# A change to a kernel

A Trainium2 kernel in raw Bass for eight cores. Each change is traced through the code before it is run; then its result is given, and at the end why.

## The inputs

From the reference program:

~~~python
kernel_name = 'mk_adaln_d1_jaxref_r8_9c6698'
~~~

The reference program's inputs, by name, type and shape, before any split over the cores:

~~~text
L0_attn_x: float32 [8, 1024, 128]
L0_attn_W_qk: float32 [128, 1024]
L0_attn_b_qk: float32 [1024]
L0_attn_W_v: float32 [128, 512]
L0_attn_b_v: float32 [512]
L0_attn_W_out: float32 [512, 128]
L0_attn_b_out: float32 [128]
L0_attn_ln_gamma: float32 [128]
L0_attn_ln_beta: float32 [128]
L0_ffn_W_lin: float32 [128, 128]
L0_ffn_b_lin: float32 [128]
L0_ffn_gate_w: float32 [8, 128]
L0_ffn_left: float32 [8, 128, 4]
L0_ffn_right: float32 [8, 4, 128]
L0_c: float32 [8, 128]
L0_wmod: float32 [128, 768]
~~~

## The kernel

This version passes the check below. Parts that the changes do not touch are left out, as marked.

~~~python
from contextlib import ExitStack
import concourse.bass as bass
from concourse import mybir
ALU = mybir.AluOpType
ACT = mybir.ActivationFunctionType
AX = mybir.AxisListType.X
F32 = mybir.dt.float32
F32R = mybir.dt.float32r
U32 = mybir.dt.uint32
I32 = mybir.dt.int32
P = 128
BANK = 512
N_CORES = 8
LN_EPS = 1e-5
RSQRT2 = 2 ** -0.5
GATE_FLOOR = 0.25
RSQRT_BITS = float(0x5F3759DF)
RSQRT_UNIT = 0.7235409043083311
RSQRT_FACTORS = [(-0.6537130386005559, 0.8935266390693527), (-3.069275774888926, 2.7565011067560543)]
STAGES = 8
def wait(eng, sem, value):
    if value > 0:
        eng.wait_ge(sem, value)
class Steps:
    def __init__(self, eng, sem):
        self.eng, self.sem, self.n = eng, sem, 0
    def did(self, instruction):
        self.n += 1
        return instruction.then_inc(self.sem, 1)
    def settle(self, n=None):
        self.eng.wait_ge(self.sem, self.n if n is None else n)
def build_adaln(nc, x, w_qk, b_qk, w_v, b_v, w_out, vectors, w_fused, right, c_col, wmod, out):
    S, D = x.shape
    H, DH = 8, w_v.shape[1] // 8
    E, R, _ = right.shape
    PAIRS = H // 2
    HALVES = S // BANK
    JT = S // P
    IT = BANK // P
    ER = E * R
    MODS = wmod.shape[1] // D
    SCALE = DH ** -0.5
    FW = D + E + ER
    SA, CA, GA, SB, CB, GB = range(MODS)
    UNITS = [(0, 0), (0, 1)] + [(p, 0) for p in range(1, PAIRS)] + [(p, 1) for p in range(1, PAIRS)]
    NU = len(UNITS)
    LAST = NU - 1
    STEPS = NU * JT
    GROUPS = STEPS // 2
    FINISHED = [max(n for n, (_, half) in enumerate(UNITS) if half == q) for q in range(HALVES)]
    FIRST = [min(n for n, (_, half) in enumerate(UNITS) if half == q) for q in range(HALVES)]
    LEAD = JT + 3
    RING = 8
    POOL_LAST = JT - 3
# ... lines 55 to 62 stand in the diff
            return ctx.enter_context(nc.sbuf_tensor(name, shape, dt))
        def sem(name):
            return ctx.enter_context(nc.semaphore(name))
        psum = ctx.enter_context(nc.psum_tensor("psum", [P, 8, BANK], F32))
        ps_rows, ps_rows2 = psum[:, 0:2, :], psum[:, 4:6, :]
        ps_o, ps_misc = psum[:, 6, :], psum[:, 7, :]
# ... lines 69 to 79 stand in the diff
            return psum[:, (2 if j < IT else 6) + j % 2, :]
        def qk_bank(p, k):
            return psum[:, 4 + k, :] if p == 0 else psum[:, 6 + k, :] if (p, k) in LATER[:EARLY] else ps_misc
        def rows_banks(r):
            return ps_rows2 if r < LEAD and r % 2 == 1 else ps_rows
# ... lines 85 to 90 stand in the diff
            return slice(q * IT, (q + 1) * IT)
        x_sb = sb("x_sb", [P, JT, D])
        xn = sb("xn", [P, JT, D])
        h_hi, h_lo = sb("h_hi", [P, S], F32R), sb("h_lo", [P, S], F32R)
# ... lines 95 to 116 left out
        ident = sb("ident", [P, P])
# ... lines 118 to 125 left out
        N_COLS = 5
        cols = sb("cols", [P, N_COLS])
        bc = sb("bc", [P, N_COLS, D])
        wf, wfb = sb("wf", [P, FW]), sb("wfb", [P, FW])
        right_bd, rightb = sb("right_bd", [P, IT, D]), sb("rightb", [P, IT, D])
        iota_u = sb("iota_u", [P, IT, E], U32)
        res = sb("res", [P, JT, D])
# ... lines 133 to 139 stand in the diff
            def __init__(self, name, tiles):
                self.st = sb(f"{name}_st", [P, tiles, 6])
                self.mv = sb(f"{name}_mv", [P, tiles, 2])
                self.ve, self.rt, self.rs = (sb(f"{name}_{n}", [P, tiles]) for n in ("ve", "rt", "rs"))
                self.tiles, self.last = tiles, 0
        norm_x = Norm("norm_x", JT)
        norm_y = [Norm(f"norm_y{q}", IT) for q in range(HALVES)]
        norm_2 = [Norm(f"norm_2{q}", IT) for q in range(HALVES)]
# ... lines 148 to 163 left out
        ff = [FeedForward(q) for q in range(HALVES)]
        def over_tiles(ap, n=IT):
            return ap.unsqueeze(1).broadcast_to([P, n, ap.shape[-1]])
# ... lines 167 to 172 left out
        ident_made, minus_made, rows_zeroed, right_zeroed, pool_own, bc_used = (
            sem(n) for n in ("ident_made", "minus_made", "rows_zeroed", "right_zeroed", "pool_own", "bc_used"))
        w_hi_made, w_lo_made, v_mm, v_made = (sem(n) for n in ("w_hi_made", "w_lo_made", "v_mm", "v_made"))
        silu_exp, silu_made, mod_mm, mod_made, cols_made, bc_turned, bc_made, res_made = (sem(n) for n in (
            "silu_exp", "silu_made", "mod_mm", "mod_made", "cols_made", "bc_turned", "bc_made", "res_made"))
        xn1st_made, xn2nd_made, x_scaled, x_turned, h_made, h_hi_made, ybias_mm, ybias_made = (
            sem(n) for n in ("xn1st_made", "xn2nd_made", "x_scaled", "x_turned", "h_made", "h_hi_made", "ybias_mm", "ybias_made"))
        h_lo_made = [sem(f"h_lo_made{q}") for q in range(HALVES)]
        first_hi_made = [sem(f"first_hi_made{k}") for k in range(4)]
        full_made, first_lo_made, qk_mm, hi_made, lo_made = (sem(n) for n in ("full_made", "first_lo_made", "qk_mm", "hi_made", "lo_made"))
        first_m_made = [sem(f"first_m_made{i}") for i in range(2)]
        m_landed = [sem(f"m_landed{i}") for i in range(2)]
        rows_mm, rows_max, mx_made, max_turned, mT_made = (sem(n) for n in (
            "rows_mm", "rows_max", "mx_made", "max_turned", "mT_made"))
        cols_mm, exp_done, weighed, summed, late_summed = (sem(n) for n in (
            "cols_mm", "exp_done", "weighed", "summed", "late_summed"))
        den_mm, den_copied, rden_made, o_copied, o_made, out_mm, y_added, dve_own = (sem(n) for n in (
            "den_mm", "den_copied", "rden_made", "o_copied", "o_made", "out_mm", "y_added", "dve_own"))
        y_rest_made, shift_mm, y_turned, x2_made, x2b_made, xn2_made, h2_turned, h2_made, fused_mm, fused_read = (sem(n) for n in (
            "y_rest_made", "shift_mm", "y_turned", "x2_made", "x2b_made", "xn2_made", "h2_turned", "h2_made", "fused_mm", "fused_read"))
        logits_made, router_exp_made, tw_made, tw_turned, twT_made, lora_mm, part_made, out_made, stored = (sem(n) for n in (
            "logits_made", "router_exp_made", "tw_made", "tw_turned", "twT_made", "lora_mm", "part_made", "out_made", "stored"))
        x_tiles = x.rearrange("(p t) d -> p t d", p=P)
        out_tiles = out.rearrange("(p t) d -> p t d", p=P)
        W_PARTS = [slice(0, 2 * P), slice(H * P, W), slice(2 * P, H * P)]
        def head_rows(head):
            return slice(head * DH, (head + 1) * DH)
        def bias(p, k):
            return (bias_k, bias_q)[k % 2][:, p:p + 1]
# ... lines 202 to 205 left out
        def weights(w, p, k):
            at = (2 * p + k % 2) * P
            return w[:, at:at + P]
        def stage_pairs(engine, at, landed):
            to, of = (w[:, at].rearrange("p (g n) -> p g n", n=2 * P) for w in (w_stage, w_qk))
            for here, there, n in ((0, DH, P), (P, 0, DH), (P + DH, 3 * DH, DH)):
                engine.dma_start(to[:, :, here:here + n], of[:, :, there:there + n]).then_inc(landed, 16)
# ... lines 213 to 223 left out
        def _(sp):
            sp.dma_start(x_sb[:, tiles_at(0), :], x_tiles[:, tiles_at(0), :]).then_inc(x_landed[0], 16)
            sp.dma_start(x_sb[:, tiles_at(1), :], x_tiles[:, tiles_at(1), :]).then_inc(x_landed[1], 16)
            sp.dma_start(wmod_sb[:], wmod).then_inc(wmod_landed, 16)
            sp.dma_start(w_stage[:, W_PARTS[1]], w_v).then_inc(wv_landed, 16)
            sp.dma_start(wo_sb[:], w_out.rearrange("(g p) n -> p g n", p=P)).then_inc(wo_landed, 16)
            sp.dma_start(bv_sb[:], b_v).then_inc(wo_landed, 16)
            sp.dma_start(vecs[:], vectors).then_inc(vecs_landed, 16)
            stage_pairs(sp, W_PARTS[2], wrest_landed)
            sp.dma_start(wf[:], w_fused).then_inc(wf_landed, 16)
            sp.wait_ge(right_zeroed, 1)
            for k in range(IT):
                sp.dma_start(right_bd[k * ER:(k + 1) * ER, k, :], right.rearrange("e r o -> (e r) o")).then_inc(right_landed, 16)
            def maxima(n):
                wait(sp, mT_made, n)
                wait(sp, cols_mm, (n - 1) * JT)
                wait(sp, rows_zeroed, 2)
                for head in range(2):
                    sp.dma_start(m_rows[n % 2][head * DH:head * DH + 1, :].rearrange("o (t n) -> o t n", n=P).bitcast(F32),
                                 mT[n % 2][head * IT:(head + 1) * IT, :].bitcast(F32)).then_inc(m_landed[n % 2], 16)
            def store(q):
                for i in range(2):
                    wait(sp, out_made, 1 if q == 0 else 3 + i * 2)
                    at = slice(q * IT + i * 2, q * IT + i * 2 + 2)
                    sp.dma_start(out_tiles[:, at, :], ff[q].x2b[:, i * 2:i * 2 + 2, :]).then_inc(stored, 16)
            for n in range(1, NU):
                maxima(n)
            for q in range(HALVES):
                store(q)
            sp.wait_ge(stored, 16 * 2 * HALVES)
        @block.gpsimd
        def _(pool):
            G = nc.gpsimd
            own = Steps(pool, pool_own)
            own.did(G.memset(ident[:], 0.0))
# ... lines 259 to 263 left out
            for head in range(2):
                G.memset(minus[head * DH:head * DH + 1, :].bitcast(F32), -1.0).then_inc(minus_made, 1)
# ... lines 266 to 269 left out
            def weights_low(i):
                at = W_PARTS[i]
# ... lines 272 to 295 left out
            def residual(i):
                q, part = divmod(i, 3)
                at = tiles_at(q)
                if part == 0:
                    wait(pool, bc_made, 2)
                    wait(pool, xn1st_made if q == 0 else xn2nd_made, IT)
                    own.did(G.tensor_tensor(res[:, at, :], xn[:, at, :], over_tiles(bc[:, 1, :]), ALU.mult))
                elif part == 1:
                    own.settle()
                    own.did(G.tensor_tensor(res[:, at, :], res[:, at, :], x_sb[:, at, :], ALU.add))
                else:
                    own.settle()
                    G.tensor_tensor(res[:, at, :], res[:, at, :], over_tiles(bc[:, 2, :]), ALU.add).then_inc(res_made, 1)
            def add_bias(q):
                wait(pool, x2_made, (q + 1) * IT)
                wait(pool, bc_used, 2)
                G.tensor_tensor(ff[q].x2b, ff[q].x2, over_tiles(bc[:, 4, :]), ALU.add).then_inc(x2b_made, 1)
            def sum_step(n, t):
# ... lines 314 to 319 left out
                so_far = probs[n * JT % RING][:] if t == 1 else total
                G.tensor_tensor(total, so_far, probs[(n * JT + t) % RING][:], ALU.add).then_inc(summed, 1)
            for n in range(NU):
                if n >= 2:
# ... lines 324 to 334 stand in the diff
            act.dma_start(cT[:], c_col).then_inc(c_landed, 16)
            stage_pairs(act, W_PARTS[0], wqk_landed)
            for to, of, first in ((bias_k, 1, 0), (bias_k, 0, 1), (bias_q, 0, 0), (bias_q, 1, 1)):
                act.dma_start(to[head_rows(first), :], b_qk[head_rows(of), first::2], allow_slow_non_contiguous=True).then_inc(bias_landed, 16)
            act.wait_ge(c_landed, 16)
            A.activation(sig[:], cT[:], ACT.Exp, scale=-1.0).then_inc(silu_exp, 1)
            def split_w(i):
                A.copy(w_hi[:, W_PARTS[i]], w_stage[:, W_PARTS[i]]).then_inc(w_hi_made, 1)
            def h_high(q):
                wait(act, x_turned, q + 1)
                wait(act, mod_made, 1)
                A.activation(h_hi[:, tokens_at(q)], x_banks[0][q], ACT.Identity, scale=modT[:, CA:CA + 1], bias=modT[:, SA:SA + 1]).then_inc(h_hi_made, 1)
            def first_high(k):
                wait(act, qk_mm, qk_at(0, k))
                A.activation(high(0, k), qk_bank(0, k), ACT.Identity, bias=bias(0, k)).then_inc(first_hi_made[k], 1)
# ... lines 350 to 355 left out
            def make_high(i):
                p, k = LATER[i]
                wait(act, qk_mm, qk_at(p, k))
                A.activation(high(p, k), qk_bank(p, k), ACT.Identity, bias=bias(p, k)).then_inc(hi_made, 1)
            def v_copy(j):
                wait(act, v_mm, j + 1)
                A.copy(v[:, j, :], v_bank(j)).then_inc(v_made, 1)
            def factors_copy(i):
                wait(act, bc_turned, i + 1)
                some = slice(0, IT) if i == 0 else slice(IT, N_COLS)
                A.copy(bc[:, some, :], as_tiles(ps_misc[:, 0:(some.stop - some.start) * D])).then_inc(bc_made, 1)
            def o_copy(n):
                wait(act, weighed, (n + 1) * JT)
                wait(act, o_made, n)
                A.copy(o_sb[:], ps_o).then_inc(o_copied, 1)
            def den_copy(n):
                wait(act, den_mm, n + 1)
# ... lines 373 to 380 stand in the diff
            def weighted_copy(q):
                wait(act, tw_turned, q + 1)
                A.copy(ff[q].twT, tw_bank).then_inc(twT_made, 1)
            def exp_step(j):
# ... lines 385 to 387 left out
                elif j >= 4:
                    wait(act, first_lo_made, min(2 * (j - 3), 4 + EARLY))
                wait(act, cols_mm, j + 1)
                A.activation(probs[j % RING][:], scores(j).rearrange("p k n -> p (k n)"), ACT.Exp, scale=SCALE).then_inc(exp_done, 1)
# ... lines 392 to 417 left out
            A.copy(m_rows[0][0:1, :], first_max[0:1, :]).then_inc(first_m_made[0], 1)
            for g in range(GROUPS):
                n, part = divmod(g, IT)
# ... lines 421 to 424 left out
                        v_copy(j)
                if n >= 1 and part == 0:
                    o_copy(n - 1)
# ... lines 428 to 438 stand in the diff
                wait(act, lora_mm, 2)
                wait(act, fused_read, IT)
# ... lines 441 to 454 stand in the diff
        def _(dve):
            V = nc.vector
            own = Steps(dve, dve_own)
# ... lines 458 to 463 stand in the diff
                    for k in range(norm.tiles):
                        own.did(V.bn_aggr(norm.mv[:, k, :], norm.st[:, k, :]))
                elif stage == 1:
                    own.did(V.tensor_scalar(norm.ve[:], norm.mv[:, :, 1], LN_EPS, None, ALU.add))
                elif stage == 2:
                    own.did(V.tensor_scalar(norm.rs[:].bitcast(I32), norm.ve[:].bitcast(I32), -0.5, RSQRT_BITS, ALU.mult, ALU.add))
                elif stage == 3:
                    own.did(V.tensor_tensor(norm.rt[:], norm.rs[:], norm.rs[:], ALU.mult))
                elif stage == 4:
                    own.did(V.scalar_tensor_tensor(out=norm.rt[:], in0=norm.rt[:], scalar=RSQRT_UNIT, in1=norm.ve[:], op0=ALU.mult, op1=ALU.mult))
                elif stage == 5:
                    for factor, (a, _) in zip((norm.ve, norm.rt), RSQRT_FACTORS):
                        own.did(V.scalar_tensor_tensor(out=factor[:], in0=norm.rt[:], scalar=a, in1=norm.rt[:], op0=ALU.add, op1=ALU.mult))
                else:
                    factor, (_, b) = ((norm.ve, norm.rt)[stage - 6], RSQRT_FACTORS[stage - 6])
                    own.did(V.scalar_tensor_tensor(out=norm.rs[:], in0=factor[:], scalar=b, in1=norm.rs[:], op0=ALU.add, op1=ALU.mult))
                norm.last = own.n
# ... lines 481 to 509 left out
            def gates(stage):
                mods, gate, col = ([tile[:, m:m + 1] for m in range(n)] for tile, n in ((modT, MODS), (gate_t, 2), (cols, N_COLS)))
                own.settle()
                if stage == 0:
                    own.did(V.tensor_scalar(mods[CB], mods[CB], 1.0, None, ALU.add))
                    for i, m in enumerate((GA, GB)):
                        own.did(V.tensor_scalar(gate[i], mods[m], -1.0, None, ALU.mult))
                if stage == 1:
                    for i, m in enumerate((GA, GB)):
                        own.did(V.tensor_tensor(gate[i], gate[i], mods[m], ALU.max))
                        own.did(V.tensor_scalar(mods[m], mods[m], 0.0, 2.0, ALU.is_ge, ALU.mult))
                if stage == 2:
                    for i, m in enumerate((GA, GB)):
                        own.did(V.tensor_scalar(gate[i], gate[i], GATE_FLOOR, None, ALU.max))
                        own.did(V.tensor_scalar(mods[m], mods[m], -1.0, None, ALU.add))
                if stage == 3:
                    for i, m in enumerate((GA, GB)):
                        own.did(V.tensor_tensor(mods[m], mods[m], gate[i], ALU.mult))
                if stage == 4:
                    own.did(V.tensor_scalar(col[0], mods[GA], vecs[:, 1:2], RSQRT2, ALU.mult, ALU.mult))
                    own.did(V.scalar_tensor_tensor(out=col[1], in0=mods[GA], scalar=RSQRT2, in1=mods[CA], op0=ALU.mult, op1=ALU.mult))
                    own.did(V.scalar_tensor_tensor(out=col[2], in0=mods[SA], scalar=vecs[:, 2:3], in1=mods[GA], op0=ALU.add, op1=ALU.mult))
                    own.did(V.tensor_copy(col[3], mods[GB]))
                    own.did(V.tensor_scalar(col[4], mods[GB], vecs[:, 3:4], None, ALU.mult))
                if stage == 5:
                    V.tensor_scalar(col[2], col[2], RSQRT2, None, ALU.mult).then_inc(cols_made, 1)
# ... lines 536 to 568 left out
            def reciprocal(n, i):
# ... lines 570 to 572 left out
                at = slice(i * P, (i + 1) * P)
# ... lines 574 to 579 left out
            def add_y(n):
                half = UNITS[n][1]
                y = y_acc[:, tokens_at(half)]
                wait(dve, out_mm, n + 1)
                wait(dve, y_added, n)
                if n == FIRST[half]:
                    V.tensor_scalar(y, ps_misc, y_bias[:], None, ALU.add).then_inc(y_added, 1)
                else:
                    V.tensor_tensor(y, ps_misc, y, ALU.add).then_inc(y_added, 1)
            def late_sum(t, at):
                j, total = LAST * JT + t, prob_sum[LAST % 2]
                wait(dve, exp_done, j + 1)
                wait(dve, *sums_before(j - 1))
                V.tensor_tensor(total[:, at], total[:, at], probs[j % RING][:, at], ALU.add).then_inc(late_summed, 1)
            def late_y(k, head):
                y, i = ff[1].yn[:, k, :], 2 * k + head
                if head == 0 and k == 0:
                    wait(dve, out_mm, NU)
# ... lines 598 to 644 stand in the diff
                own.settle()
                for k in range(IT):
                    own.did(V.max(c.top[:, k, :], c.lt[:, k, 0:E]))
                own.settle()
                V.tensor_tensor(c.lg, c.lt[:, :, 0:E], c.top[:, :, 0:1].broadcast_to([P, IT, E]), ALU.subtract).then_inc(logits_made, 1)
            def route(q):
                c = ff[q]
                for k in range(IT):
                    own.did(V.max_index(c.topi[:, k, :], c.top[:, k, :], c.lt[:, k, 0:E]))
                own.settle()
                own.did(V.tensor_tensor(c.sel0, iota_u[:], c.topi[:, :, 0:1].broadcast_to([P, IT, E]), ALU.is_equal))
                own.did(V.tensor_tensor(c.sel1, iota_u[:], c.topi[:, :, 1:2].broadcast_to([P, IT, E]), ALU.is_equal))
                own.settle()
                own.did(V.tensor_tensor(c.sel0, c.sel0, c.sel1, ALU.add))
                own.settle()
                wait(dve, router_exp_made, q + 1)
                own.did(V.tensor_tensor(c.sel0, c.sel0, c.ex, ALU.mult))
                chosen = own.n
                own.did(V.tensor_reduce(c.rsm, c.ex, AX, ALU.add))
                own.settle(chosen)
                V.tensor_tensor(c.tw.rearrange("p (t e r) -> p t e r", t=IT, r=R), c.lt[:, :, E:E + ER].rearrange("p t (e r) -> p t e r", r=R),
                                c.sel0.unsqueeze(3).broadcast_to([P, IT, E, R]), ALU.mult).then_inc(tw_made, 1)
            def read_rest(q):
                own.settle()
                own.did(V.reciprocal(ff[q].rrs, ff[q].rsm))
                for t in range(IT):
                    read_linear(q, t)
# ... lines 672 to 700 left out
            for g in range(GROUPS):
                n, part = divmod(g, IT)
# ... lines 703 to 706 left out
                if g - 1 in BETWEEN:
                    make_low(BETWEEN[g - 1])
                if 1 <= n < LAST and part in (1, 3):
                    reciprocal(n - 1, part - 1)
                if 2 * g + 1 + LEAD < STEPS:
                    row_max(2 * g + 1 + LEAD)
                if 2 <= n < LAST and part == 2:
                    add_y(n - 2)
                if n < LAST and part == 2:
# ... lines 716 to 724 stand in the diff
                if (n, part) == (LAST - 1, 3):
                    for k in range(IT):
                        y_moments(0, k)
                    y_norm(0)
                if (n, part) == (LAST, 0):
                    x2_norm(0)
                    for k in range(IT):
                        reciprocal(LAST - 1, k)
# ... lines 733 to 746 stand in the diff
            marks = []
            for i in range(IT + 2):
                if i < IT:
                    late_y(i, 0)
                    marks.append([own.n])
                if 1 <= i <= IT:
                    own.settle(marks[i - 1][0])
                    late_y(i - 1, 1)
                    marks[i - 1].append(own.n)
# ... lines 756 to 765 stand in the diff
            route(1)
            read_rest(1)
            for i in range(2):
                output(i)
        @block.tensor
        def _(pe):
            T = nc.tensor
            def x_turn(q):
                for k in range(IT):
                    wait(pe, xn1st_made if q == 0 else xn2nd_made, k + 1)
                    for banks in x_banks:
                        mm = T.transpose(banks[q][:, k * P:(k + 1) * P], xn[:, q * IT + k, :], ident[:])
                mm.then_inc(x_turned, 1)
# ... lines 779 to 790 left out
            def v_product(j):
                bank, at, toks = v_bank(j), W_PARTS[1], slice(j * P, (j + 1) * P)
# ... lines 793 to 802 left out
            def rows(r):
                n, i = row_at(r)
                pair, half = UNITS[n]
                q0, keys = half * BANK + i // 2 * P, tokens_at(i % 2)
                if i == 0:
                    high_there(pair, 0)
                    high_there(pair, 2 * half + 1)
                if i == 1:
                    high_there(pair, 2)
                wait(pe, rows_max, r - 1 if r < LEAD else r)
                for head in range(2):
                    at = head_rows(head)
                    mm = T.matmul(rows_banks(r)[:, head, :], q_hi[at, pair, q0:q0 + P], k_hi[at, pair, keys], start=True, stop=True)
                mm.then_inc(rows_mm, 1)
# ... lines 817 to 819 left out
            def turn_first_max():
                wait(pe, mx_made, 1)
                for i in range(2 * IT):
                    row = i // IT * DH
                    mm = T.matmul(first_max[row:row + 1, i % IT * P:(i % IT + 1) * P], mx[:, i:i + 1], ident[:], start=True, stop=True)
                mm.then_inc(max_turned, 1)
            def columns(j):
# ... lines 827 to 835 left out
                for i, (k_part, q_part) in enumerate(((k_hi, q_hi), (k_hi, q_lo), (k_lo, q_hi))):
                    for head in range(2):
                        at = head_rows(head)
# ... lines 839 to 845 left out
                for head in range(2):
                    at = head_rows(head)
                    mm = T.matmul(banks[:, head, :], minus[at, :], m_rows[n % 2][at, :], start=False, stop=True)
                mm.then_inc(cols_mm, 1)
            def weigh(j):
# ... lines 851 to 854 left out
                for head in range(2):
                    h = 2 * UNITS[n][0] + head
                    mm = T.matmul(ps_o[head * DH:(head + 1) * DH, :], v[:, t, h * DH:(h + 1) * DH],
                                  probs[j % RING][:, head * BANK:(head + 1) * BANK], start=(t == 0), stop=(t == JT - 1))
                mm.then_inc(weighed, 1)
            def denominators(n):
                wait(pe, *sums_before(n * JT + JT - 1))
                for head in range(2):
                    mm = T.matmul(ps_misc[head * DH:(head + 1) * DH, :], ones[:], prob_sum[n % 2][:, head * BANK:(head + 1) * BANK],
                                  start=True, stop=True)
                mm.then_inc(den_mm, 1)
            def project(n):
                wait(pe, o_made, n + 1)
                T.matmul(ps_misc, wo_sb[:, UNITS[n][0], :], oT[:], start=True, stop=True).then_inc(out_mm, 1)
            def late_denominators():
                for head in range(2):
                    wait(pe, late_summed, JT - 1 - POOL_LAST + head)
                    for k in range(IT):
                        at, i = head * BANK + k * P, 2 * k + head
                        mm = T.matmul(late_den[:, i:i + 1], prob_sum[LAST % 2][:, at:at + P], ones[:, 0:1], start=True, stop=True)
                mm.then_inc(den_mm, 1)
            def late_project():
                wait(pe, o_copied, NU)
                for k in range(IT):
                    for head in range(2):
                        at = head_rows(head)
                        mm = T.matmul(y_late[head][:, k * P:(k + 1) * P], o_sb[at, k * P:(k + 1) * P], wo_sb[at, UNITS[LAST][0], :], start=True, stop=True)
                mm.then_inc(out_mm, 1)
            def shift_product():
                wait(pe, bc_used, 1)
                T.matmul(ps_misc[:, 0:FW], modT[:, SB:SB + 1].broadcast_to([P, P]), wfb[:], start=True, stop=True).then_inc(shift_mm, 1)
            def turn_factors(some):
                wait(pe, cols_made, 1)
                for k in some:
                    at = slice(k % IT * D, (k % IT + 1) * D)
                    mm = T.transpose(ps_misc[:, at], cols[:, k:k + 1].broadcast_to([P, P]), ident[:])
                mm.then_inc(bc_turned, 1)
            def y_turn(q, k):
                T.transpose(y_tile(q, k), y_acc[:, q * BANK + k * P:q * BANK + (k + 1) * P], ident[:]).then_inc(y_turned, 1)
# ... lines 894 to 907 stand in the diff
                T.transpose(tw_bank, ff[q].tw, ident[:]).then_inc(tw_turned, 1)
            def experts(q):
                wait(pe, twT_made, q + 1)
                for i in range(2):
                    T.matmul(lora_bank(q, i), ff[q].twT, rightb[:, i * 2:i * 2 + 2, :].rearrange("p t d -> p (t d)"),
                             start=True, stop=True).then_inc(lora_mm, 1)
            def keep_warm(bank, n):
# ... lines 915 to 921 stand in the diff
                for m in range(n):
                    mm = T.matmul(bank[:, m:m + 1], wmod_sb[:, (first + m) * D:(first + m + 1) * D], sig[:], start=True, stop=True)
                mm.then_inc(mod_mm, 1)
            modulation(ps_misc, SA, 2)
# ... lines 926 to 946 left out
            for p in range(PAIRS):
                mm = T.matmul(late_mods[:, MODS:MODS + 1], wo_sb[:, p, :], bv_sb[:, p:p + 1], start=(p == 0), stop=(p == PAIRS - 1))
# ... lines 949 to 969 left out
            rows(8)
            pe.wait_ge(full_made, 5)
            turn_first_max()
            for r in range(9, LEAD):
                rows(r)
            pe.wait_ge(v_made, 4)
# ... lines 976 to 1007 stand in the diff
                    for k in range(IT):
                        y_turn(0, k)
                if g == 0:
                    pe.wait_ge(full_made, 5)
# ... lines 1012 to 1017 stand in the diff
                    pe.wait_ge(v_made, JT)
                else:
                    weigh(j - 2)
                    weigh(j - 1)
# ... lines 1022 to 1029 stand in the diff
                        pe.wait_ge(mT_made, n)
                    denominators(n - 1)
# ... lines 1032 to 1037 stand in the diff
                        pe.wait_ge(lo_made, 2 * n + 2)
# ... lines 1039 to 1052 stand in the diff
                y_turn(1, k)
            weigh(STEPS - 1)
            late_denominators()
# ... lines 1056 to 1063 stand in the diff
                fused(1, i)
# ... lines 1065 to 1070 stand in the diff
    return bank[:, k * F_STRIDE:(k + 1) * F_STRIDE]
def kernel(L0_attn_x, L0_attn_W_qk, L0_attn_b_qk, L0_attn_W_v, L0_attn_b_v, L0_attn_W_out, L0_attn_b_out,
           L0_attn_ln_gamma, L0_attn_ln_beta, L0_ffn_W_lin, L0_ffn_b_lin, L0_ffn_gate_w, L0_ffn_left,
           L0_ffn_right, L0_c, L0_wmod):
# ... lines 1075 to 1107 left out
~~~

## The check

Each version is built for the chip and then run in the instruction-level simulator with its race detector on. The run must end, and the outputs must be finite and agree with the reference within bounds. A version can fail by a data race, a semaphore race, a deadlock, NaN or inf, wrong values, a read of memory that it has not written, or a refusal by the build. The simulator fills memory that was never written with NaN and refuses most reads of bytes that still belong to an earlier tile.

## Change 1, to the kernel above

~~~diff
--- before.py
+++ after.py
@@ -55,8 +55,8 @@
     ROW_ORDER = list(range(0, JT, 2)) + list(range(1, JT, 2))
     LATER = [(1, 0), (1, 1), (1, 2), (2, 0), (2, 1), (2, 2), (3, 0), (3, 1), (3, 2), (1, 3), (2, 3), (3, 3)]
     EARLY = 2
-    BETWEEN = {3: 4, 5: 5, 7: 6, 9: 7, 11: 8, 13: 9, 17: 10, 21: 11}
-    BEHIND = {0: 2, 1: 3}
+    BETWEEN = {3: 4, 5: 5, 7: 6, 9: 7, 13: 9, 17: 10, 21: 11}
+    BEHIND = {0: 2, 1: 3, 11: 8}
     assert D == P and 2 * DH == P and JT == 2 * IT and ER * IT == P and HALVES == 2
     with ExitStack() as ctx:
         def sb(name, shape, dt=F32):
@@ -69,11 +69,12 @@
         x_banks = [psum[:, 2, :], psum[:, 3, :]], [psum[:, 0, :], psum[:, 1, :]]
         late_mods = psum[:, 2, :]
         first_max = psum[:, 6, :]
-        f_banks = [psum[:, 0, :], psum[:, 1, :]]
+        f_banks = [[psum[:, 0, :], psum[:, 1, :]], [psum[:, 3, :], psum[:, 4, :]]]
+        small = psum[:, 0, 0:8 * IT]
         y_late = [psum[:, 3, :], psum[:, 4, :]]
         late_den = ps_misc[:, 0:2 * IT]
         tw_bank = psum[:, 5, 0:P]
-        warm_bank = psum[:, 4, :]
+        warm_bank = psum[:, 5, :]
         def scores(j):
             return psum[:, 2 + j % 2 * 2:4 + j % 2 * 2, :]
         def v_bank(j):
@@ -85,6 +86,8 @@
         def row_at(r):
             n, i = divmod(r, JT)
             return n, ROW_ORDER[i]
+        def h2_bank(q, i):
+            return ps_misc[:, i * 2 * P:(i + 1) * 2 * P] if q == 0 else f_banks[1][i][:, 0:2 * P]
         def y_tile(q, k):
             return psum[:, 1 + q, k * P:(k + 1) * P]
         def tiles_at(q):
@@ -133,7 +136,7 @@
         shift_bias = sb("shift_bias", [P, E + ER])
         late_rden = sb("late_rden", [P, 2 * IT])
         def lora_bank(q, i):
-            return ps_o[:, i * 2 * P:(i + 1) * 2 * P] if q == 0 else psum[:, 2 + i, 0:2 * P]
+            return ps_o[:, i * 2 * P:(i + 1) * 2 * P] if q == 0 else psum[:, 2 - i, 0:2 * P]
         def as_tiles(bank):
             return bank.rearrange("p (t d) -> p t d", d=D)
         class Norm:
@@ -324,11 +327,13 @@
                     normalize(n - 2)
                 for t in range(1, JT if n < LAST else POOL_LAST + 1):
                     sum_step(n, t)
-                    if 4 <= n <= 6 and t in (3, 6):
-                        residual(2 * (n - 4) + (t == 6))
+                    if 4 <= n <= 6 and t == 4:
+                        residual(n - 4)
+            for i in range(3, 6):
+                residual(i)
+            add_bias(1)
             pool.wait_ge(part_made, IT)
             G.tensor_tensor(ff[0].x2b, ff[0].x2b, ff[0].yn, ALU.add).then_inc(out_made, 1)
-            add_bias(1)
         @block.scalar
         def _(act):
             A = nc.scalar
@@ -373,8 +378,8 @@
                 wait(act, rden_made, n * IT)
                 A.copy(den_sb[:], ps_misc).then_inc(den_copied, 1)
             def h2_copy(q, i):
-                wait(act, h2_turned, q * 2 + i + 1)
-                A.copy(ff[q].h2T[:, i * 2 * P:(i + 1) * 2 * P], f_banks[i][:, 0:2 * P]).then_inc(h2_made, 1)
+                wait(act, h2_turned, 2 if q == 0 else i + 3)
+                A.copy(ff[q].h2T[:, i * 2 * P:(i + 1) * 2 * P], h2_bank(q, i)).then_inc(h2_made, 1)
             def router_exp(q):
                 wait(act, logits_made, q + 1)
                 A.activation(ff[q].ex, ff[q].lg, ACT.Exp).then_inc(router_exp_made, 1)
@@ -428,11 +433,11 @@
                     den_copy(n - 1)
                 if g in BETWEEN:
                     make_high(BETWEEN[g])
+                if (n, part) in ((2, 3), (3, 3)):
+                    factors_copy(n - 2)
                 if g in BEHIND:
                     make_high(BEHIND[g])
-                if (n, part) in ((3, 3), (4, 3)):
-                    factors_copy(n - 3)
-                if (n, part) == (LAST, 2):
+                if (n, part) == (LAST, 1):
                     for i in range(2):
                         h2_copy(0, i)
             def output_part():
@@ -441,14 +446,14 @@
                 for t in range(IT):
                     A.activation(ff[0].yn[:, t, :], as_tiles(lora_bank(0, t // 2))[:, t % 2, :], ACT.Identity,
                                  scale=ff[0].rrs[:, t:t + 1]).then_inc(part_made, 1)
+            router_exp(0)
             act.wait_ge(y_turned, 2 * IT)
             A.copy(ff[1].yn, as_tiles(psum[:, 2, :])).then_inc(y_rest_made, 1)
             o_copy(LAST)
-            router_exp(0)
             weighted_copy(0)
-            output_part()
             for i in range(2):
                 h2_copy(1, i)
+            output_part()
             router_exp(1)
             weighted_copy(1)
         @block.vector
@@ -458,6 +463,29 @@
             def moments(norm, tiles, first=0, n=IT):
                 for k in range(n):
                     own.did(V.bn_stats(norm.st[:, first + k, :], tiles[:, k, :]))
+            def inverse_std_psum(norm, stage):
+                ve, rs, rt, first, second = (small[:, i * IT:(i + 1) * IT] for i in range(5))
+                own.settle(norm.last if stage else None)
+                if stage == 0:
+                    for k in range(IT):
+                        own.did(V.bn_aggr(norm.mv[:, k, :], norm.st[:, k, :]))
+                elif stage == 1:
+                    own.did(V.tensor_scalar(ve, norm.mv[:, :, 1], LN_EPS, None, ALU.add))
+                elif stage == 2:
+                    for to in (rs, norm.rs[:]):
+                        own.did(V.tensor_scalar(to.bitcast(I32), ve.bitcast(I32), -0.5, RSQRT_BITS, ALU.mult, ALU.add))
+                elif stage == 3:
+                    own.did(V.tensor_tensor(norm.ve[:], rs, norm.rs[:], ALU.mult))
+                elif stage == 4:
+                    for to in (rt, norm.rt[:]):
+                        own.did(V.scalar_tensor_tensor(out=to, in0=norm.ve[:], scalar=RSQRT_UNIT, in1=ve, op0=ALU.mult, op1=ALU.mult))
+                elif stage == 5:
+                    for factor, (a, _) in zip((first, second), RSQRT_FACTORS):
+                        own.did(V.scalar_tensor_tensor(out=factor, in0=rt, scalar=a, in1=norm.rt[:], op0=ALU.add, op1=ALU.mult))
+                else:
+                    factor, (_, b) = ((first, second)[stage - 6], RSQRT_FACTORS[stage - 6])
+                    own.did(V.scalar_tensor_tensor(out=norm.rs[:], in0=factor, scalar=b, in1=norm.rs[:], op0=ALU.add, op1=ALU.mult))
+                norm.last = own.n
             def inverse_std(norm, stage):
                 own.settle(norm.last if stage else None)
                 if stage == 0:
@@ -598,47 +626,51 @@
                     wait(dve, y_rest_made, 1)
                 own.did(V.scalar_tensor_tensor(out=y, in0=y_late[head][:, k * P:(k + 1) * P], scalar=late_rden[:, i:i + 1],
                                                in1=y, op0=ALU.mult, op1=ALU.add))
+            def y_at(q, k):
+                return y_tile(0, k) if q == 0 else ff[1].yn[:, k, :]
+            def x2_at(q, k):
+                return y_tile(0, k) if q == 0 else ff[1].x2[:, k, :]
             def y_moments(q, k):
                 if q == 0:
                     wait(dve, y_turned, IT)
-                own.did(V.bn_stats(norm_y[q].st[:, k, :], y_tile(q, k) if q == 0 else ff[q].yn[:, k, :]))
+                own.did(V.bn_stats(norm_y[q].st[:, k, :], y_at(q, k)))
             def y_norm(q):
                 c, norm = ff[q], norm_y[q]
                 for stage in range(STAGES):
-                    inverse_std(norm, stage)
+                    (inverse_std_psum if q == 0 else inverse_std)(norm, stage)
                     if 1 <= stage <= IT:
                         k = stage - 1
-                        own.did(V.scalar_tensor_tensor(out=c.yn[:, k, :], in0=y_tile(q, k) if q == 0 else c.yn[:, k, :],
+                        own.did(V.scalar_tensor_tensor(out=y_at(q, k), in0=y_at(q, k),
                                                        scalar=norm.mv[:, k, 0:1], in1=bc[:, 0, :], op0=ALU.subtract, op1=ALU.mult))
                 own.settle()
                 wait(dve, res_made, q + 1)
                 for i in range(IT + 1):
                     if i < IT:
-                        V.scalar_tensor_tensor(out=c.x2[:, i, :], in0=c.yn[:, i, :], scalar=norm.rs[:, i:i + 1],
+                        V.scalar_tensor_tensor(out=x2_at(q, i), in0=y_at(q, i), scalar=norm.rs[:, i:i + 1],
                                                in1=res[:, q * IT + i, :], op0=ALU.mult, op1=ALU.add).then_inc(x2_made, 1)
                     if i >= 1:
                         wait(dve, x2_made, q * IT + i)
-                        own.did(V.bn_stats(norm_2[q].st[:, i - 1, :], c.x2[:, i - 1, :]))
+                        own.did(V.bn_stats(norm_2[q].st[:, i - 1, :], x2_at(q, i - 1)))
             def x2_norm(q):
                 c, norm = ff[q], norm_2[q]
                 for stage in range(STAGES):
-                    inverse_std(norm, stage)
+                    (inverse_std_psum if q == 0 else inverse_std)(norm, stage)
                     if 1 <= stage <= IT:
                         k = stage - 1
-                        V.tensor_scalar(c.yn[:, k, :], c.x2[:, k, :], norm.mv[:, k, 0:1], None, ALU.subtract).then_inc(xn2_made, 1)
+                        V.tensor_scalar(c.yn[:, k, :], x2_at(q, k), norm.mv[:, k, 0:1], None, ALU.subtract).then_inc(xn2_made, 1)
                     if stage == IT + 1 and q == 0:
-                        own.did(V.tensor_tensor(c.x2b, c.x2, over_tiles(bc[:, 4, :]), ALU.add))
+                        own.did(V.tensor_tensor(c.x2b, as_tiles(psum[:, 1, :]), over_tiles(bc[:, 4, :]), ALU.add))
                 own.settle()
             def read_router(q, t):
                 c, i, k = ff[q], t // 2, t % 2
                 wait(dve, fused_mm, q * 2 + i + 1)
-                own.did(V.scalar_tensor_tensor(out=c.lt[:, t, :], in0=f_tile(f_banks[i], k)[:, D:FW], scalar=norm_2[q].rs[:, t:t + 1],
+                own.did(V.scalar_tensor_tensor(out=c.lt[:, t, :], in0=f_tile(f_banks[q][i], k)[:, D:FW], scalar=norm_2[q].rs[:, t:t + 1],
                                                in1=shift_bias[:], op0=ALU.mult, op1=ALU.add))
             def read_linear(q, t):
                 c, i, k = ff[q], t // 2, t % 2
                 if q == 1:
                     wait(dve, x2b_made, 1)
-                V.scalar_tensor_tensor(out=c.x2b[:, t, :], in0=f_tile(f_banks[i], k)[:, 0:D], scalar=norm_2[q].rs[:, t:t + 1],
+                V.scalar_tensor_tensor(out=c.x2b[:, t, :], in0=f_tile(f_banks[q][i], k)[:, 0:D], scalar=norm_2[q].rs[:, t:t + 1],
                                        in1=c.x2b[:, t, :], op0=ALU.mult, op1=ALU.add).then_inc(fused_read, 1)
             def logits(q):
                 c = ff[q]
@@ -716,9 +748,9 @@
                     max_rows(n + 1)
                 if 1 <= n < LAST and part in (1, 3):
                     reciprocal(n - 1, part)
-                if n in (2, 3) and part < 3:
-                    gates((n - 2) * 3 + part)
-                if (n, part) == (5, 0):
+                if n in (0, 1) and part < 3:
+                    gates(n * 3 + part)
+                if (n, part) == (4, 0):
                     gated_weights()
                 if (n, part) == (5, 3):
                     scaled_weights()
@@ -733,14 +765,15 @@
                     normalize(LAST - 1)
                 if (n, part) == (LAST, 2):
                     add_y(LAST - 2)
-            add_y(LAST - 1)
+                    for k in range(IT):
+                        read_router(0, k)
+                    logits(0)
             for t in range(POOL_LAST + 1, JT - 1):
                 late_sum(t, slice(0, 2 * BANK))
+            add_y(LAST - 1)
             for head in range(2):
                 late_sum(JT - 1, slice(head * BANK, (head + 1) * BANK))
-            for k in range(IT):
-                read_router(0, k)
-            logits(0)
+            route(0)
             wait(dve, den_mm, LAST + 1)
             own.did(V.reciprocal(late_rden[:], late_den))
             own.settle()
@@ -756,10 +789,9 @@
                 if i >= 2:
                     own.settle(marks[i - 2][1])
                     y_moments(1, i - 2)
-            route(0)
-            read_rest(0)
             y_norm(1)
             x2_norm(1)
+            read_rest(0)
             for k in range(IT):
                 read_router(1, k)
             logits(1)
@@ -894,14 +926,14 @@
             def h2_turn(q, i):
                 for k in range(2):
                     wait(pe, xn2_made, q * IT + i * 2 + k + 1)
-                    mm = T.transpose(f_banks[i][:, k * P:(k + 1) * P], ff[q].yn[:, i * 2 + k, :], ident[:])
+                    mm = T.transpose(h2_bank(q, i)[:, k * P:(k + 1) * P], ff[q].yn[:, i * 2 + k, :], ident[:])
                 mm.then_inc(h2_turned, 1)
             def fused(q, i):
                 wait(pe, bc_used, 2)
                 wait(pe, h2_made, q * 2 + i + 1)
                 for k in range(2):
                     at = slice((i * 2 + k) * P, (i * 2 + k + 1) * P)
-                    mm = T.matmul(f_tile(f_banks[i], k)[:, 0:FW], ff[q].h2T[:, at], wfb[:], start=True, stop=True)
+                    mm = T.matmul(f_tile(f_banks[q][i], k)[:, 0:FW], ff[q].h2T[:, at], wfb[:], start=True, stop=True)
                 mm.then_inc(fused_mm, 1)
             def weighted_turn(q):
                 wait(pe, tw_made, q + 1)
@@ -915,7 +947,7 @@
                 for _ in range(n):
                     T.matmul(bank, ident[:], over_tiles(ident[:]), start=True, stop=True)
             pe.wait_ge(ident_made, 1)
-            keep_warm(f_banks[0], 4)
+            keep_warm(f_banks[0][0], 4)
             pe.wait_ge(wmod_landed, 16)
             pe.wait_ge(silu_made, 1)
             def modulation(bank, first, n):
@@ -976,32 +1008,38 @@
             for g in range(GROUPS):
                 n, part = divmod(g, IT)
                 j = 2 * g
-                if j + LEAD < STEPS:
+                if 0 < g and j + LEAD < STEPS:
                     rows(j + LEAD)
                 columns(j)
                 if g == 0:
-                    pe.wait_ge(rows_max, LEAD)
+                    pe.wait_ge(rows_max, LEAD - 1)
                 columns(j + 1)
-                if j + 1 + LEAD < STEPS:
+                if g == 0:
+                    rows(LEAD)
+                elif j + 1 + LEAD < STEPS:
                     rows(j + 1 + LEAD)
                 if part == 1 and 1 <= n <= 5:
                     pe.wait_ge(den_copied, n)
                     qk_product(BETWEEN[g])
-                if part == 2 and n >= 2:
+                if part == 2 and 2 <= n < LAST:
                     if n <= 5:
                         pe.wait_ge(lo_made, n + 5 if n > 2 else 6)
                     else:
                         pe.wait_ge(den_copied, n)
                     project(n - 2)
-                if part == 3 and n <= 2:
+                if part == 3 and n <= 1:
                     pe.wait_ge(mT_made, n + 1)
                     qk_product(BETWEEN[g])
-                if part == 3 and n in (3, 4):
+                if part == 3 and n in (2, 3):
                     pe.wait_ge(mT_made, n + 1)
-                    turn_factors(range(0, IT) if n == 3 else range(IT, N_COLS))
+                    turn_factors(range(0, IT) if n == 2 else range(IT, N_COLS))
                 if part == 3 and n == 5:
                     pe.wait_ge(mT_made, n + 1)
                     shift_product()
+                if part == 3 and n == LAST:
+                    pe.wait_ge(rden_made, (LAST - 1) * IT + 1)
+                    for i in range(2):
+                        fused(0, i)
                 if part == 3 and n == 6:
                     pe.wait_ge(y_added, FINISHED[0] + 1)
                     pe.wait_ge(rows_max, STEPS)
@@ -1012,6 +1050,7 @@
                     v_product(4)
                     pe.wait_ge(full_made, 6)
                     v_product(5)
+                    rows(LEAD + 1)
                     for i in range(6, JT):
                         pe.wait_ge(v_made, i - 1)
                         v_product(i)
@@ -1022,8 +1061,8 @@
                 if part == 0 and n >= 1:
                     if n <= 3:
                         pe.wait_ge(lo_made, 2 * n + 1)
-                    elif n <= 5:
-                        pe.wait_ge(bc_made, n - 3)
+                    elif n == 4:
+                        pe.wait_ge(bc_made, 2)
                     elif n == 6:
                         pe.wait_ge(bc_used, 2)
                     else:
@@ -1032,6 +1071,8 @@
                 if g in BEHIND:
                     if g == 1:
                         pe.wait_ge(lo_made, 1)
+                    if g > 1:
+                        pe.wait_ge(bc_made, 1)
                     qk_product(BEHIND[g])
                 if part == 2 and n < LAST:
                     if n < 2:
@@ -1039,14 +1080,16 @@
                     else:
                         pe.wait_ge(y_added, n - 1)
                     turn_max(n + 1)
-                if (n, part) == (LAST, 2):
+                if (n, part) == (LAST, 1):
+                    pe.wait_ge(den_copied, LAST)
                     for i in range(2):
                         h2_turn(0, i)
+                if (n, part) == (LAST, 2):
+                    pe.wait_ge(h2_made, 2)
+                    project(LAST - 2)
                 if (n, part) == (LAST, 3):
                     pe.wait_ge(y_added, LAST - 1)
                     project(LAST - 1)
-                    for i in range(2):
-                        fused(0, i)
             weigh(STEPS - 2)
             pe.wait_ge(y_added, LAST)
             for k in range(IT):
@@ -1056,8 +1099,7 @@
             late_project()
             weighted_turn(0)
             experts(0)
-            wait(pe, fused_read, IT)
-            keep_warm(f_banks[0], 7)
+            keep_warm(warm_bank, 5)
             for i in range(2):
                 h2_turn(1, i)
             for i in range(2):
@@ -1065,6 +1107,7 @@
             keep_warm(warm_bank, 2)
             weighted_turn(1)
             pe.wait_ge(y_rest_made, 1)
+            pe.wait_ge(fused_read, IT)
             experts(1)
 F_STRIDE = 256
 def f_tile(bank, k):
~~~

### Trace

**1. Hunks in order.**
- Tables: product 8 moves from `BETWEEN[11]` to `BEHIND[11]`.
- Banks: `f_banks[1]` is banks 3/4, `small` is bank 0, `warm_bank` is bank 5. `h2_bank(0,·)` is `ps_misc`, and `lora_bank(1,·)` is banks 2/1.
- Pool: residuals are spread differently, and `add_bias(1)` precedes the `part_made` wait.
- ACT: `h2_copy` waits, `factors_copy` at (2,3)/(3,3), `h2_copy(0)` at (7,1), a new tail order.
- DVE: `inverse_std_psum`, y and x2 of half 0 in bank 1, earlier gates, earlier router reads, `route(0)` before the late denominators.
- PE: rows 11 and 12 delayed, factor turns earlier, `fused(0)` at (7,3), `project(5)` at the end of (7,2), a new tail.

**2. New PSUM operands.** Stage 3 reads `rs` (PSUM) and `norm.rs` (SBUF). Stage 4 reads `norm.ve` and PSUM `ve`. Stage 5 reads `rt` (PSUM) and `norm.rt`. Stages 6 and 7 read a PSUM factor and `norm.rs`. The x2b add reads bank 1 and `bc`. The Trainium skill's PSUM page allows one PSUM tensor input per Vector instruction and 4-byte writes, and each of these has at most one and writes 32-bit data. `small` uses columns 0..19 of 32. The values match the old stages: rs², times unit and ve, two quadratics, two products with rs.

**3. Own-engine ordering.** Every stage starts with `own.settle(norm.last if stage else None)`, and each duplicate write is counted with `own.did`. In-place `y_at(0,k)` follows the full settle at stage 0, after `bn_stats`. x2 is written after `own.settle()`, and its `bn_stats` waits `x2_made` i. These reads are ordered.

**4. Does `small` in bank 0 meet row scores?** The last rows call is r=63, at j=52, g=26 = (6,2). PE at (6,3) executes `pe.wait_ge(rows_max, STEPS)` before `y_turn(0,k)`, and DVE waits `y_turned` 4 in `y_moments`. Bank 0 is free then. Bank 1 holds the turned y, and PE does not write it again until `fused(0,1)`.

**5. Can `fused(0)` overwrite banks 0/1 while x2_norm(0) runs?** `h2_made` 2 only implies `xn2_made` 4, which comes before stages 5..7 and the x2b read. The added `pe.wait_ge(rden_made, (LAST - 1) * IT + 1)` waits for 25. With IT counts per unit, 25 is the first of `reciprocal(LAST - 1, k)`, placed after `x2_norm(0)`, which ends in `own.settle()`. That wait closes both banks. The body of `reciprocal` is partly left out.

**6. `ps_misc` in unit 7.**
- (7,0): denominators(6), copied by ACT to give `den_copied` 7.
- (7,1): PE waits `den_copied` 7, then turns four tiles into bank 7. ACT waits `h2_turned` 2 for both copies, so it never reads while PE still writes the bank.
- (7,2): PE waits `h2_made` 2, then project(5); DVE add_y(5) gives `y_added` 6.
- (7,3): PE waits `y_added` 6, then project(6); add_y(6) gives 7.
- `late_den` is written after PE's `y_added` 7 wait.

Each handover has a wait.

**7. Cycle in unit 7?** DVE at (7,2) waits `fused_mm` 1,2. PE issues these at (7,3) before project(6), needing `h2_made` 2 and `rden_made` 25, both produced from DVE work at (7,0). DVE normalize(6) may wait for project(5); that needs only h2 copies and `o_made` 6 from Pool. ACT's exps for j=62,63 need PE columns, which do not wait on the DVE late sums. No cycle appears.

**8. Product 8.** At g=11 PE turns factors after `mT_made` 3, waits `bc_made` 1, then issues the product. ACT's order is factors_copy(0), make_high(8). At (3,0) PE waits `lo_made` 7; indices 2..8 supply seven if the first two count on `first_lo_made`, whose cap is `4 + EARLY`. rows(36) needs this high part at g=12, after ACT's g=11. DVE's `make_low` for BEHIND entries is in left-out lines; a generic `BEHIND` lookup would be needed there.

**9. Other `ps_misc` waits.** At (3,3) turn_factors(4..4) follows `mT_made` 4, and (4,0) waits `bc_made` 2. Unit 5 now takes the else branch; a printed line near there is `pe.wait_ge(mT_made, n)`, and 5 is the count of turn_max(5), the last user. That matches.

**10. First rows.** columns(1) writes banks 4/5. The last row there is r=9, so `rows_max` 10 is enough. rows(11) itself waits `rows_max` 11, and rows(12) waits 12. Could `full_made` 6 need row_max(12) first? PE now waits it before rows(12). The producer's place is left out, so this stays open. `full_made` 5 is already waited before the loop, and 6 frees bank 7 from the second early product, so it plausibly comes in the prologue. From g=1 rows are 13, 14 and on, and none is skipped.

**11. Gates.** They run at (0,0)..(1,2), six stages, and `cols_made` precedes (2,3). They alter CB, GA and GB, while `h_high` reads CA and SA. The `late_mods` bank 2 is reused by `v_product(0)` and columns(0), so its evacuation precedes them. `vecs` is read at (1,1); its landing wait is not printed. gated_weights at (4,0) follows ACT's (3,3) copies with no dependence back on DVE g=16.

**12. Pool.** residual(2) at n=6, t=4 gives `res_made` 1 before DVE needs it at (6,3), and it depends only on exps up to j=52. residual(3..5) gives 2, then `add_bias(1)` waits `x2_made` 8, which y_norm(1) produces from `res_made` 2. `part_made` comes afterwards, so there is no cycle. ff[0].x2 has no printed reader left.

**13. Tail.** ACT's router_exp(0) needs logits(0) from (7,2). route(0) gives `tw_made` 1. keep_warm on bank 5 follows experts(0), whose `twT_made` 1 proves the ACT read of `tw_bank` done. h2_turn(1) into banks 3/4 waits `xn2_made` 5 and up, after all late_y reads. fused(1,i) rewrites a bank after its own `h2_made` 3+i. experts(1) uses bank 2 after `y_rest_made` and bank 1 after `fused_read` 4. ACT's output_part waits `fused_read` 4, given by read_rest(0), which needs nothing from ACT after h2_copy(1).

**14. Weighing.** The riskiest new access is fused(0) over banks 0/1 while DVE finishes x2_norm(0), and the `rden_made` 25 wait closes it. What remains is unseen: make_low for g=11, the `full_made` 6 producer and the `vecs` wait, any of which would more likely give a hang or a race. No printed line shows a fault, so a pass is forecast.

Verdict before the run: it passes the check (chance of passing: 75 in 100).

### Result

The version failed with a semaphore race.

~~~text
SemaphoreRace: DVE (I-1404) increments semaphore 188:out_made from 1 to 2 and is not ordered after SP (I-103)'s wait for it >= 1, which can be met by Pool (I-353) (incremented it to 1) and also by this update: on hardware the wait may pass after either.
~~~

## Trying a fix

SP's `store(0)` waits for `out_made` >= 1. Pool's final add supplies count 1, and DVE's update from 1 to 2 likely belongs to the left-out `output(0)`, since `store(1)` waits for 3 and 5. Before the change, Pool raised `out_made` first and then ran `add_bias(1)`. DVE's `wait(dve, x2b_made, 1)` in `read_linear` therefore put its outputs after Pool's increment. The change moves `add_bias(1)` ahead of the `part_made` wait, so `x2b_made` no longer carries that order. An uncounted increment that can also meet the wait must follow either the wait or the increments counted by it. DVE has to wait for `out_made` 1 before its outputs. A wait there, rather than the old Pool order, keeps the early bias add. The other printed waits reordered here count increments of a single engine, except those for `o_made` 7, to which Pool and DVE both add.

~~~diff
--- before.py
+++ after.py
@@ -798,4 +798,5 @@
             route(1)
             read_rest(1)
+            wait(dve, out_made, 1)
             for i in range(2):
                 output(i)
~~~

DVE's increments now follow Pool's first one, so SP's wait for 1 can be met by Pool alone, and the later targets 3 and 5 keep their counts. The new wait closes no cycle: Pool needs `x2_made` 8 and `part_made` 4, while ACT's `output_part` needs `lora_mm` 2 and `fused_read` 4, all supplied before it. No memory is added. The left-out body of `output` and a hidden second race remain the risks. Chance of passing: 88 in 100.

The patched version passed the check.

The run confirms that DVE's wait for `out_made` 1 restores the missing order; the patched version was not run on a chip. It cures the fault, but gives up any overlap of the DVE's outputs with Pool's final add. The wait could also stand before `read_rest(1)`, holding that call too. "The other printed waits reordered here count increments of a single engine", those for `o_made` 7 excepted, is partly a guess: the bodies that raise `lo_made` and `rden_made` are left out.

## Why change 1 failed

The rule behind the message is that an increment which a wait did not count, but which can also meet it, must be ordered after that wait or after the increments that it counted. What protected `store(0)` before was Pool's program order joined to the DVE's wait on `x2b_made`. On a chip the output could be wrong (not run): a DVE increment arriving first would let SP store `ff[0].x2b` while Pool's sum is unfinished.

The trace in hindsight. Step 12 is where the fault was missed. It saw the moved call and closed it with "`part_made` comes afterwards, so there is no cycle." It tested only for deadlock and assumed the old order carried nothing else. It never listed who increments `out_made` or what waits on it, and no other step visited `store(q)`.

The printed line `wait(sp, out_made, 1 if q == 0 else 3 + i * 2)` hints at a mixed count: Pool's one, and likely four from the DVE, whose `output` is left out.

Step 13 noted what `output_part` and `read_rest(0)` wait for, but did not ask whether Pool's add must finish before `output(i)`. In the failing version it need not. `router_exp(1)` follows `output_part()` on ACT, and `route(1)` waits for it, which orders the DVE after the `part_made` increments but not after Pool's add. Step 14's "No printed line shows a fault" passes over this lost order, although the DVE's increments themselves stand in left-out lines, and its forecast of a pass was wrong.

To carry over. When two statements on one engine are exchanged, list what each one's increment proved to its waiters about the other. If a semaphore has two producers, find for each wait the edge that orders the uncounted increments after the wait or after the counted ones, and check that it survives.
